# A change to a kernel

A Trainium2 kernel in raw Bass. Each change is traced through the code before it is run; then its result is given, and at the end why.

## The inputs

From the reference program:

~~~python
kernel_name = 'mk_recurrent_d2_jaxref_r8_69b37c'
~~~

The reference program's inputs, by name, type and shape:

~~~text
L0_attn_x: float32 [8, 512, 128]
L0_attn_Wq: float32 [128, 128]
L0_attn_bq: float32 [128]
L0_attn_Wk: float32 [128, 128]
L0_attn_bk: float32 [128]
L0_attn_Wv: float32 [128, 128]
L0_attn_bv: float32 [128]
L0_ffn_gate: float32 [128, 8]
L0_ffn_W1: float32 [8, 128, 256]
L0_ffn_b1: float32 [8, 256]
L0_ffn_W2: float32 [8, 256, 128]
L0_ffn_b2: float32 [8, 128]
L1_attn_norm_w: float32 [128]
L1_attn_in_proj_w: float32 [512, 128]
L1_attn_conv_w: float32 [256, 4]
L1_attn_conv_b: float32 [256]
L1_attn_x_proj_w: float32 [40, 256]
L1_attn_dt_proj_w: float32 [256, 8]
L1_attn_dt_proj_b: float32 [256]
L1_attn_A_log: float32 [256, 16]
L1_attn_D: float32 [256]
L1_attn_out_proj_w: float32 [128, 256]
L1_ffn_centroids: float32 [8, 128]
L1_ffn_gamma: float32 [8, 128]
L1_ffn_beta: float32 [8, 128]
L1_ffn_W1: float32 [8, 512, 128]
L1_ffn_b1: float32 [8, 512]
L1_ffn_W2: float32 [8, 128, 512]
L1_ffn_b2: float32 [8, 128]
~~~

## The kernel

This version passes the check below. Parts that the changes do not touch are left out, as marked.

~~~python
from contextlib import ExitStack
import numpy as np
import concourse.bass as bass
from concourse import mybir
F32 = mybir.dt.float32
BF16 = mybir.dt.bfloat16
I32, U32 = mybir.dt.int32, mybir.dt.uint32
ALU = mybir.AluOpType
# ... lines 9 to 15 stand in the diff
NCH = E * H0 // 128
ST = (T - E) // 128 + E
NG = -(-ST // 4)
HC = H1 // 128
DI, NS, TAPS, RANK = 256, 16, 4, 8
NH = DI // 128
STEPS = NS * NH
# ... lines 23 to 29 stand in the diff
        if c < NCH:
            if c % (NCH // E) == 0:
                out.append(("gb", c // (NCH // E)))
            out.append(("h", c))
        if c >= LAG:
            out.append(("m", c - LAG))
    return out
def tile_steps():
    out = [("xs", 0), ("ld", 1)]
    for j in range(ST + 2):
        if j < ST:
            out.append(("h", j))
        if j % 4 == 1 and j // 4 + 1 < NG:
            k = j // 4 + 1
            out.append(("xs", k))
            if k + 1 < NG:
                out.append(("ld", k + 1))
        if 1 <= j <= ST:
            out.append(("t", j - 1))
# ... lines 49 to 62 stand in the diff
    + at("A", 0.1953, 0.1993, [("b2", 0)]) + at("A", 0.1980, 0.2480, each("p", NT)) + at("A", 0.2783, 0.2883, [("o", 0)])
    + at("A", 0.2180, 0.8074, chunk_steps())
    + at("A", 0.8551, 0.8591, [("silu", 0)]) + at("A", 0.9351, 0.9451, [("ft", 0)])
    + at("H", 0.0400, 0.0500, [("keep", 0)]) + at("H", 0.3100, 0.3200, [("ln1", 0)])
    + at("H", 0.3700, 0.3904, [("x1T", 0), ("hT", 0)]) + at("H", 0.4304, 0.5204, each("xi", NH) + each("z", NH))
    + at("H", 0.5610, 0.5710, [("sc", 0)]) + at("H", 0.6275, 0.6375, [("bc", 0)]) + at("H", 0.6583, 0.6983, each("dl", NH))
    + at("H", 0.7259, 0.7359, [("rk", 0)]) + at("H", 0.7424, 0.7524, [("ln", 0)]) + at("H", 0.7883, 0.8483, each("du", NH))
# ... lines 70 to 82 stand in the diff
def slots(groups):
    return [[(g, s) for t, g, s in PLACES if g in groups and int(t * STEPS) == k] for k in range(STEPS)]
JOBS = {g: [s for gg, s in ORDER if gg == g and (g, s[0]) not in NO_BANK] for g in "AHFC"}
BANK = {}
for _g, _s in ORDER:
    if (_g, _s[0]) not in NO_BANK:
        BANK[_g, _s] = len(BANK) % BANKS
IN_BANK = {g: [[s for s in JOBS[g] if BANK[g, s] == k] for k in range(BANKS)] for g in "AHFC"}
LINKS = {("dve", "A"): 32, ("dve", "H"): 48, ("pool", "A"): 2, ("pool", "H"): 8}
class Batch:
    def __init__(self, eng, reg, plus, products=None):
        self.eng, self.reg, self.plus = eng, reg, plus
# ... lines 95 to 97 left out
    def of(self, k, more=0):
        if self.reg is None:
            return self.plus * k + more
        if k not in self.products:
            self.products[k] = self.eng.snap(self.reg * k)
        return self.products[k] + (self.plus * k + more)
# ... lines 104 to 113 left out
def build(nc, ins, out, xs_dram, ys_dram, kept_dram):
    nc.disable_value_cache = True
    ctx = ExitStack()
    with ctx:
        def sb(name, shape, dt=F32):
            return ctx.enter_context(nc.sbuf_tensor(name, shape, dt))
        def sem(name):
            return ctx.enter_context(nc.semaphore(name))
        hs = sb("hs", [128, 2, H1])
        hsT = sb("hsT", [128, 2, H1])
        W = {"b1r": hs[0:96, 0], "b2r": hs[0:96, 1, 0:D], "before": hs[:, 1, D:D + 128]}
        betaM = hsT[:].rearrange("p a b -> p (a b)")[:, 0:E * 96]
# ... lines 126 to 128 left out
        sel = sb("sel", [96, 32, 128], BF16)
# ... lines 130 to 134 left out
        Aneg = sb("Aneg", [128, NH * NS])
        ident = W["ident"]
# ... lines 137 to 142 left out
        xr = sb("xr", [128, NT, D])
        ot = sb("ot", [128, NT, D])
# ... lines 145 to 161 left out
        cv, ec = prob[:, 0:NH], prob[:, NH:2 * NH]
# ... lines 163 to 175 left out
        gbs = sb("gbs", [128, 2, T])
        hid = sb("hid", [128, 4, T])
        se, g0T = hid[:, 0], hid[:, 1]
# ... lines 179 to 185 left out
        zg = sb("zg", [128, 2, NH, T])
        bc3 = sb("bc3", [96, 2, T], BF16)
        dt8 = sb("dt8", [128, T])
        delta = sb("delta", [128, 2, NH, T])
        du = sb("du", [128, 2, NH, T])
        am = sb("am", [128, NT])
        alpha = sb("alpha", [128, 2, NT])
# ... lines 193 to 199 left out
        posf = sb("posf", [128, NT])
        pos = sb("pos", [128, 2, NT], U32)
        upto = sb("upto", [1, ST, E])
        texf = sb("texf", [1, ST])
# ... lines 204 to 222 stand in the diff
        chain = {k: sem("chain_%s_%s" % k) for k in LINKS}
# ... lines 224 to 232 stand in the diff
        def filled(eng, g, step, b):
            eng.wait_ge(ready[g], b.of(len(JOBS[g]), JOBS[g].index(step) + 1))
        def emptied(eng, g, step, b):
            k = BANK[g, step]
            eng.wait_ge(free[g][k], b.of(len(IN_BANK[g][k]), IN_BANK[g][k].index(step) + 1))
        def bank_free(eng, g, step, it, groups):
# ... lines 239 to 242 left out
            at = run.index((g, step))
            if at:
                gg, s = run[at - 1]
                emptied(eng, gg, s, it + AHEAD[gg])
            else:
                before = jobs_of(groups_of(it.plus - 1) if it.reg is None else "AHF")
# ... lines 249 to 273 stand in the diff
            return ap.rearrange("p (i d) -> p i d", i=NT)
        class Link:
            def __init__(self, eng, who, g, b):
                self.eng, self.key, self.b, self.n = eng, (who, g), b, 0
            def __call__(self, ins):
# ... lines 279 to 281 left out
                self.eng.wait_ge(chain[self.key], self.b.of(LINKS[self.key], self.n))
            def end(self):
                if self.n < LINKS[self.key]:
                    self.eng.sem_inc(chain[self.key], LINKS[self.key] - self.n)
        def run(eng, body, after_first=None, before_scan=None):
# ... lines 287 to 300 left out
        LOADS = {"small": ["ident", "rowsel", "first", "before", "full", "tile_no", "wqT", "wkT", "wvT", "bq", "bk", "bv", "gate"],
# ... lines 302 to 304 left out
                 "ffn1": ["centT", "gammaT", "betaT", "w1f", "b1r", "w2f", "b2r"]}
        @block.sync
        def _(sp):
            def load_x(b):
                n = b.of(1)
                if b.reg is not None:
                    n = nc.s_assert_within(n, 3, NB - 1, skip_runtime_bounds_check_because="the loop ends before the last batch")
# ... lines 312 to 318 stand in the diff
                    if g == "F" and g in groups:
                        b = it
                        tiles_k = min(4, ST - 4 * k)
                        if name == "ld":
                            filled(sp, g, ("xs", k - 1), b)
                            sp.dma_start(xs_in[:, 0:tiles_k], xs_dram[4 * k:4 * k + tiles_k].rearrange("i p d -> p i d")
                                         ).then_inc(sig["xs_ld"], 16)
                        elif name == "st":
# ... lines 327 to 334 stand in the diff
                        sp.wait_ge(sig["x1"], b.of(1))
                        sp.sem_inc(sig["sp_go"], 1)
                        load_x(b)
                    elif g == "H" and g in groups and name == "fetch":
                        b = it + 1
                        if "F" in groups:
                            filled(sp, "F", ("xs", NG - 1), it)
                            sp.sem_inc(sig["sp_go"], 1)
                        sp.wait_ge(sig["put"], b.of(16 * NT, 16 * NT))
                        sp.dma_start(xs_in[:], xs_dram[0:4].rearrange("i p d -> p i d")).then_inc(sig["xs_ld"], 16)
                    elif g == "H" and g in groups and name == "keep":
                        b = it + 1
                        since(sp, sig["xr"], b.of(16, -16))
                        sp.sem_inc(sig["sp_go"], 1)
                        sp.wait_ge(sig["x1"], b.of(1, 1))
                        sp.dma_start(kept_dram[1 - par].rearrange("(i p) d -> p i d", p=128), x_tok[:]
                                     ).then_inc(sig["kept"], 16)
                    elif g == "C" and g in groups and name == "xr":
                        b = it + -1
                        since(sp, sig["ot"], b.of(1))
                        sp.sem_inc(sig["sp_go"], 1)
                        sp.wait_ge(sig["kept"], b.of(16, 16))
                        sp.dma_start(xr[:], kept_dram[1 - par].rearrange("(i p) d -> p i d", p=128)
                                     ).then_inc(sig["xr"], 16)
                    elif g == "C" and g in groups and name == "op":
                        b = it + -1
                        sp.wait_ge(sig["ot"], b.of(1, 1))
                        sp.dma_start(out[b.of(1)].rearrange("(i p) d -> p i d", p=128), ot[:]).then_inc(sig["out"], 16)
            load_x(Batch(sp, None, 0))
            for part, names in LOADS.items():
                for name in names:
                    sp.dma_start(W[name][96:96 + RANK] if name == "dtpT" else W[name][:], ins[name][0]).then_inc(loads[part], 16)
            sp.wait_ge(prep_dve, 1)
            for k in range(NG):
                n = min(4, ST - 4 * k)
                sp.dma_start(xs_dram[4 * k:4 * k + n].rearrange("i p d -> p i d"), fe[:, 0:n]).then_inc(sig["xs_zero"], 16)
            run(sp, body)
            sp.wait_ge(sig["out"], 16 * NB)
        @block.tensor
        def _(pe):
            mm = nc.tensor.matmul
            pe.wait_ge(loads["small"], 16 * len(LOADS["small"]))
            pe.wait_ge(prep_dve, 1)
            def a_step(g, step, it, par, groups):
# ... lines 379 to 424 left out
                elif name == "ft":
                    pe.wait_ge(sig["g0T"], b.of(1, 1))
                    for t in range(NT):
                        last = nc.tensor.transpose(w[:, t * 128:(t + 1) * 128], g0T[:, t * 128:(t + 1) * 128], ident[:])
                elif name == "x1T":
                    pe.wait_ge(sig["xn1"], b.of(1, 1))
                    for t in range(NT):
                        last = nc.tensor.transpose(w[:, t * 128:(t + 1) * 128], xn1_tok[:, par, t], ident[:])
                elif name == "hT":
                    pe.wait_ge(sig["ht"], b.of(1, 1))
# ... lines 435 to 472 left out
                if last is not None and (g, name) not in NO_BANK:
                    last.then_inc(ready[g], 1)
            def expert_step(step, b):
                g = "A"
                name, i = step
                if name == "b2":
# ... lines 479 to 482 left out
                    return mm(facc[:], W["b2a"][:], gTf[:], start=True, stop=False)
                if name == "gb":
                    if i == 0:
                        pe.wait_ge(sig["g_split"], b.of(1, 1))
                    return mm(bank(g, step)[:], sel[:, i], g3[:], start=True, stop=True)
# ... lines 488 to 494 stand in the diff
            expert_of = {}
            def f_step(step, it, par, groups):
                b = it
                g = "F"
# ... lines 499 to 505 left out
                if name == "xs":
                    if i == 0:
                        pe.wait_ge(sig["pos"], b.of(1, 1))
                    pe.wait_ge(sig["xs_ld"], b.of(16 * NG, 16 * (i + 1)))
                    for t in range(min(4, ST - 4 * i)):
                        last = nc.tensor.transpose(w[:, t * 128:(t + 1) * 128], xs_in[:, t], ident[:])
                    last.then_inc(ready[g], 1)
                elif name == "h":
                    if i % 4 == 0:
                        emptied(pe, g, ("xs", i // 4), b)
                    mm(w[:], sel[:, bass.ds(e, 1)].rearrange("p a b -> p (a b)"), b1p[:], start=True, stop=False)
                    mm(w[:], xsT[:, i // 4 % 2, i % 4 * 128:(i % 4 + 1) * 128], W["w1f"][:, bass.ds(e * H1, H1)],
                       start=False, stop=True).then_inc(ready[g], 1)
                elif name == "t":
                    emptied(pe, g, ("h", i), b)
                    for c in range(HC):
                        last = nc.tensor.transpose(w[:, c * 128:(c + 1) * 128], hs[:, i % 2, c * 128:(c + 1) * 128], ident[:])
# ... lines 523 to 544 stand in the diff
                pe.wait_ge(sig["yo"], b.of(1, 1))
                for t in range(NT):
                    for h in range(NH):
                        last = mm(bank("C", ("op", 0))[:, t * 128:(t + 1) * 128], du[:, par, h, t * 128:(t + 1) * 128],
                                  W["woutT"][:, h * 128:(h + 1) * 128], start=(h == 0), stop=(h == NH - 1))
                last.then_inc(ready["C"], 1)
            def do(g, step, it, par, groups):
                if g in "AH":
                    a_step(g, step, it, 1 - par, groups)
                elif g == "F":
                    f_step(step, it, par, groups)
                elif step[0] == "op":
                    project(it, groups)
# ... lines 558 to 563 stand in the diff
                    return
                if it.is_(0):
# ... lines 566 to 582 stand in the diff
                pe.wait_ge(prep_dve, 4)
            run(pe, body, beta_products, weights_wait)
        @block.scalar
        def _(act):
            def go(out, in_, func, **k):
                return nc.scalar.activation(out, in_, func, **k)
            def expert_step(step, b):
                g = "A"
                name, i = step
# ... lines 592 to 599 stand in the diff
                    go(hid[:, i % 4], bank(g, step)[:], ACT.Relu, bias=W["b1a"][:, i:i + 1]
                       ).then_inc(free[g][BANK[g, step]], 1)
            def a_step(g, step, b, par):
                name, i = step
                fr = free[g][BANK[g, step]] if (g, name) not in NO_BANK else None
# ... lines 605 to 607 left out
                elif name == "xT":
                    filled(act, g, step, b)
                    since(act, sig["usedA"], b.of(NCH))
                    go(xnT[:], w[:], ACT.Copy).then_inc(fr, 1)
                elif name == "gl":
                    act.wait_ge(sig["g_in"], b.of(1, 1))
                    go(gp[:], gt[:], ACT.Exp).then_inc(sig["g_exp"], 1)
                elif name == "q":
                    filled(act, g, step, b)
                    go(qT, w[:], ACT.Identity, bias=bqs[:], scale=1.0 / D).then_inc(fr, 1)
                elif name == "k":
                    filled(act, g, step, b)
                    go(kT, w[:], ACT.Identity, bias=W["bk"][:]).then_inc(fr, 1)
                elif name == "s":
                    act.wait_ge(sig["smax"], b.of(NT, i + 1))
                    go(prob[:, i], w[:], ACT.Exp, bias=nmax[:, i:i + 1], accum_out=rsum[:, i:i + 1]).then_inc(fr, 1)
                elif name == "p":
                    filled(act, g, step, b)
                    go(probT[:, i], w[:], ACT.Copy).then_inc(fr, 1)
                elif name == "gT":
                    filled(act, g, step, b)
                    go(gTf[:], w[0:E], ACT.Copy)
                    go(g3[:], w[0:96], ACT.Copy).then_inc(sig["g_hi"], 1)
                elif name == "silu":
                    act.wait_ge(sig["usedA"], b.of(NCH, NCH))
                    go(se, facc[:], ACT.Tanh, scale=0.5).then_inc(sig["siluA_e"], 1)
                elif name == "x1T":
                    filled(act, g, step, b)
                    go(xn1T[:], w[:], ACT.Copy).then_inc(fr, 1)
                elif name == "hT":
                    filled(act, g, step, b)
                    go(hT, w[:], ACT.Copy).then_inc(fr, 1)
                elif name == "xi":
                    filled(act, g, step, b)
                    go(xpad[:, i, TAPS - 1:], w[:], ACT.Copy).then_inc(fr, 1)
                elif name == "z":
                    filled(act, g, step, b)
                    go(zr[:, i], w[:], ACT.Copy, scale=0.5)
                    go(ez[:, i], w[:], ACT.Tanh, scale=0.5).then_inc(fr, 1)
                    act.wait_ge(sig["cv"], b.of(NH, i + 1))
                    go(ec[:, i], cv[:, i], ACT.Tanh).then_inc(sig["ec"], 1)
                elif name == "bc":
                    filled(act, g, step, b)
                    go(dt8[96:96 + RANK], w[96:96 + RANK], ACT.Copy)
                    go(bc3[:, par], w[0:96], ACT.Copy).then_inc(sig["bc_hi"], 1)
                elif name == "sc":
                    act.wait_ge(sig["hot"], b.of(1, 1))
                    go(alpha[:, par], am[:], ACT.Exp, scale=-1.0).then_inc(sig["a_exp"], 1)
                elif name == "dl":
                    filled(act, g, step, b)
                    go(rl[:, i], w[:], ACT.Relu, bias=W["dtb"][:, i:i + 1])
                    go(ab[:, i], w[:], ACT.Abs, bias=W["dtb"][:, i:i + 1]).then_inc(fr, 1)
                    emptied(act, g, step, b)
                    go(ab[:, i], ab[:, i], ACT.Exp, scale=-1.0).then_inc(sig["e_out"], 1)
                elif name == "ln":
                    for h in range(NH):
                        act.wait_ge(sig["e_out"], b.of(NH, h + 1))
                        go(cv[:, h], ab[:, h], ACT.Ln, bias=1.0).then_inc(sig["sp"], 1)
            def f_step(step, b, par):
                g = "F"
                name, i = step
                if (g, name) not in NO_BANK:
# ... lines 670 to 712 stand in the diff
                    a_step(g, step, it + AHEAD[g], 1 - par)
                elif g == "F":
                    f_step(step, it, par)
# ... lines 716 to 733 stand in the diff
                            do(g, step, it, par)
            def decay_rates():
                act.wait_ge(loads["mamba"], 16 * len(LOADS["mamba"]))
                go(Aneg[:], W["alog"][:], ACT.Exp).then_inc(prep_act, 1)
# ... lines 738 to 743 left out
        def _(dve):
# ... lines 745 to 773 left out
            def a_step(g, step, b, par, with_a):
                name, i = step
                fr = free[g][BANK[g, step]] if (g, name) not in NO_BANK else None
# ... lines 777 to 786 left out
                elif name == "v":
                    filled(dve, g, step, b)
                    V.tensor_tensor(v_tok, tiles(w[:]), W["bv"][:].unsqueeze(1).broadcast_to([128, NT, D]), ALU.add
                                    ).then_inc(fr, 1)
# ... lines 791 to 793 left out
                elif name == "gl":
# ... lines 795 to 799 left out
                    dve.sem_inc(fr, 1)
# ... lines 801 to 819 left out
                elif name == "o":
                    filled(dve, g, step, b)
                    since(dve, sig["out"], b.of(16, -32))
# ... lines 823 to 830 stand in the diff
                elif name == "ft":
                    filled(dve, g, step, b)
                    V.scalar_tensor_tensor(tmp, tiles(w[:]), 0.5, s_tok, ALU.mult, ALU.mult).then_inc(fr, 1)
                    emptied(dve, g, step, b)
                    since(dve, sig["kept"], b.of(16))
                    V.tensor_tensor(x_tok[:], x_in[:], tmp, ALU.add).then_inc(sig["x1"], 1)
                elif name == "ln1":
                    if with_a:
                        filled(dve, "A", ("o", 0), b + 1)
                    dve.wait_ge(sig["x1"], b.of(1, 1))
                    moments(g, x_tok, "mean1")
                    dve.wait_ge(sig["rstd1"], b.of(1, 1))
# ... lines 843 to 845 left out
                    last.then_inc(sig["xn1"], 1)
                    dve.wait_ge(sig["xn1"], b.of(1, 1))
                    for t in range(NT):
                        last = V.tensor_scalar(ht_tok[:, t], xn1_tok[:, par, t], rstd2[:, t:t + 1], None, ALU.mult)
                    last.then_inc(sig["ht"], 1)
                    lk[g](V.memset(xpad[:, :, 0:TAPS - 1], 0.0))
                elif name == "xi":
# ... lines 853 to 862 left out
                    last.then_inc(sig["cv"], 1)
                elif name == "z":
                    dve.wait_ge(sig["ec"], b.of(NH, i + 1))
# ... lines 866 to 868 left out
                    V.scalar_tensor_tensor(zg[:, par, i], ez[:, i], 1.0, zr[:, i], ALU.add, ALU.mult
                                           ).then_inc(sig["zg"], 1)
                elif name == "bc":
                    split_rest(g, step, b, bc3[:, par], "bc_hi", "bc3")
                elif name == "sc":
# ... lines 874 to 878 left out
                    dve.wait_ge(sig["a_exp"], b.of(1, 1))
                    lk[g](V.tensor_scalar(alpha[:, par], alpha[:, par], 1.0, None, ALU.add))
                    V.reciprocal(alpha[:, par], alpha[:, par]).then_inc(sig["alpha"], 1)
                elif name == "rk":
# ... lines 883 to 898 left out
                    V.tensor_copy(pos[:, par], posf[:]).then_inc(sig["pos"], 1)
                elif name == "dl":
                    dve.wait_ge(sig["e_out"], b.of(NH, i + 1))
                    lk[g](V.tensor_scalar(ez[:, i], ab[:, i], 1.0, -1.0, ALU.add, ALU.add))
                    lk[g](V.scalar_tensor_tensor(ez[:, i], ez[:, i], -1.0, ab[:, i], ALU.mult, ALU.add))
                    V.tensor_tensor(rl[:, i], rl[:, i], ez[:, i], ALU.add).then_inc(sig["e_kept"], 1)
                elif name == "du" and i == 0:
                    finish_delta(dve, V, lk[g], i, b, par)
            def f_step(step, b, par):
                g = "F"
                name, i = step
                if name == "ft":
                    dve.wait_ge(sig["got"], b.of(16 * NT, 16 * NT))
                    dve.wait_ge(sig["alpha"], b.of(1, 1))
                    for t in range(NT):
                        last = V.scalar_tensor_tensor(fe[:, t], fe[:, t], alpha[:, par, t:t + 1],
                                                      xn1_tok[:, par, t], ALU.mult, ALU.add)
                    last.then_inc(sig["r1"], 1)
                    dve.wait_ge(sig["r1"], b.of(1, 1))
# ... lines 918 to 943 stand in the diff
                    V.tensor_tensor(ot[:], tiles(bank("C", step)[:]), xn1_tok[:, par], ALU.add
                                    ).then_inc(free["C"][BANK["C", step]], 1)
                    emptied(dve, "C", step, b)
                    dve.wait_ge(sig["g1"], b.of(1, 1))
                    V.scalar_tensor_tensor(ot[:], ot[:], 0.5, g1[:], ALU.mult, ALU.mult).then_inc(sig["s1"], 1)
            def do(g, step, it, par, groups):
                if g in "AH":
                    a_step(g, step, it + AHEAD[g], 1 - par, "A" in groups)
                elif g == "F":
                    f_step(step, it, par)
                else:
                    c_step(step, it + -1, 1 - par)
            def body(it, par, groups):
# ... lines 957 to 972 stand in the diff
                            do(g, step, it, par, groups)
                for g in "AH":
                    if g in groups:
                        lk[g].end()
            def prepare():
                def own(ins):
                    own.n += 1
                    ins.then_inc(prep_own, 1)
                    dve.wait_ge(prep_own, own.n)
                own.n = 0
                def split(raw, parts, n):
                    own(V.tensor_copy(parts[:], raw))
                    own(V.tensor_tensor(raw, raw, parts[:], ALU.subtract))
                    V.tensor_copy(parts[32:64], raw[32:64])
                    own(V.tensor_copy(midp[64:96, 0:n], raw[64:96]))
                    own(V.tensor_tensor(parts[64:96], raw[64:96], midp[64:96, 0:n], ALU.subtract))
                dve.wait_ge(prep_pe, 1)
# ... lines 990 to 996 stand in the diff
                dve.wait_ge(prep_act, 1)
# ... lines 998 to 1003 stand in the diff
                dve.wait_ge(loads["ffn1"], 16 * len(LOADS["ffn1"]))
                V.memset(betaM, 0.0).then_inc(prep_memset, 1)
                dve.wait_ge(prep_memset, 1)
# ... lines 1007 to 1020 left out
            V.tensor_copy(before_b[:], W["before"])
            V.tensor_scalar(mask_b[:], ident[:], -(2.0 ** 126), None, ALU.mult).then_inc(prep_dve, 1)
            run(dve, body, after_first, prepare)
        @block.gpsimd
        def _(pool):
            G = nc.gpsimd
            lk = {}
            def a_step(g, step, b, par):
                name, i = step
                if name in ("ln0", "ln1"):
# ... lines 1031 to 1033 left out
                    last = G.tensor_tensor(rstd[:], ve[:], neghalf[:], ALU.pow)
                    if name == "ln0":
                        last.then_inc(sig["rstd0"], 1)
                    else:
                        lk[g](last)
                        lk[g](G.tensor_tensor(q2[:], rstd[:], rstd[:], ALU.mult))
# ... lines 1040 to 1047 stand in the diff
                        if b.is_(0):
                            pool.wait_ge(sig["xs_zero"], 16 * NG)
                        since(pool, sig["xs_ld"], b.of(16 * NG))
                        pool.sem_inc(sig["go"], 1)
                    G.indirect_dma_start(xs_dram.rearrange("i p d -> (i p) d"),
                                         bass.IndirectOffsetOnAxis(pos[:, par, i:i + 1], 0),
                                         xn1_tok[:, par, i], None).then_inc(sig["put"], 16)
                elif name == "du" and i == 1:
                    finish_delta(pool, G, lk[g], i, b, par)
            def f_step(step, b, par):
                g = "F"
                name, i = step
                if name == "get":
                    if i == 0:
                        pool.wait_ge(sig["ys_out"], b.of(16 * NG, 16 * NG))
                        since(pool, sig["g1"], b.of(1))
                        pool.sem_inc(sig["go"], 1)
                    G.indirect_dma_start(fe[:, i], None, ys_dram.rearrange("i p d -> (i p) d"),
                                         bass.IndirectOffsetOnAxis(pos[:, par, i:i + 1], 0)).then_inc(sig["got"], 16)
# ... lines 1067 to 1075 stand in the diff
                elif g == "F":
                    f_step(step, it, par)
                elif step[0] == "op":
                    b = it + -1
                    pool.wait_ge(sig["s1"], b.of(1, 1))
                    pool.wait_ge(sig["xr"], b.of(16, 16))
                    G.tensor_tensor(ot[:], ot[:], xr[:], ALU.add).then_inc(sig["ot"], 1)
            def body(it, par, groups):
                for g in "AH":
                    lk[g] = Link(pool, "pool", g, it + AHEAD[g])
# ... lines 1086 to 1096 stand in the diff
                            do(g, step, it, par)
                for g in "AH":
                    if g in groups:
                        lk[g].end()
            run(pool, body)
def layouts(i):
# ... lines 1103 to 1108 left out
    bc3 = np.concatenate([bcrows] * 3 + [xp[:RANK]], 0).T
# ... lines 1110 to 1134 left out
def kernel(**inputs):
# ... lines 1136 to 1145 left out
    xs_dram, ys_dram = (nc.dram_tensor(n, (ST, 128, D), F32, kind="Internal").ap() for n in ("xs_dram", "ys_dram"))
# ... lines 1147 to 1150 left out
~~~

## The check

Each version is built for the chip and then run in the instruction-level simulator with its race detector on. The run must end, and the outputs must be finite and agree with the reference within bounds. A version can fail by a data race, a semaphore race, a deadlock, NaN or inf, wrong values, a read of memory that it has not written, or a refusal by the build. The simulator fills memory that was never written with NaN and refuses most reads of bytes that still belong to an earlier tile. The race detector takes semaphore waits and drains, with what follows from them, as order. Queue order serves between TensorE's matmuls and transposes, except in the row-tile case below; on another engine it does not order a compute instruction's write after an earlier compute instruction's read, whatever the distance. It also counts as data races, when nothing orders them, two engines on one PSUM bank and 32-partition quadrant, reads included; two matmuls from different row tiles of one tiling mode into one bank and quadrant; and two Pool instructions in which different Q7 cores both read or both write the same 16 partitions, the cores being counted from each operand's start partition. A wait on an engine's compute instruction covers its earlier compute instructions. Most reads of SBUF or PSUM bytes last written under another tensor's name are refused, padding included.

## Change 1, to the kernel above

~~~diff
--- before.py
+++ after.py
@@ -9,7 +9,6 @@
 ACT = mybir.ActivationFunctionType
 AX = mybir.AxisListType
 NB, T, D = 8, 512, 128
-SUM_LAG = 2
 NT = T // 128
 E = 8
 H0, H1 = 256, 512
@@ -23,7 +22,10 @@
 EPS = 1e-5
 PAIRED = 1 + (NB - 3) // 2 * 2
 LAG = 3
-BANKS = 4
+BANKS = 3
+ROT = 2
+DECAYS = 4
+STATES = 4
 def chunk_steps():
     out = []
     for c in range(NCH + LAG):
@@ -49,14 +51,16 @@
         if j >= 2:
             out.append(("y", j - 2))
             if (j - 2) % 4 == 3 or j - 2 == ST - 1:
-                out += [("ye", (j - 2) // 4), ("st", (j - 2) // 4)]
+                out.append(("st", (j - 2) // 4))
     return out
+def group_tiles(k):
+    return range(4 * k, min(4 * k + 4, ST))
 def at(group, start, end, steps):
     return [(start + (end - start) * k / len(steps), group, s) for k, s in enumerate(steps)]
 def each(name, n):
     return [(name, i) for i in range(n)]
 PLACES = (
-    at("C", 0.0000, 0.0040, [("xr", 0)]) + at("C", 0.0000, 0.0040, [("y", 0)]) + at("C", 0.0459, 0.0499, [("op", 0)])
+    at("C", 0.0000, 0.0040, [("xr", 0)]) + at("C", 0.0350, 0.0390, [("y", 0)]) + at("C", 0.0700, 0.0740, [("op", 0)])
     + at("A", 0.0000, 0.0100, [("xin", 0)]) + at("A", 0.0300, 0.0400, [("ln0", 0)]) + at("A", 0.0600, 0.0700, [("xT", 0)])
     + at("A", 0.0700, 0.1100, [("gl", 0), ("q", 0), ("k", 0), ("v", 0)])
     + at("A", 0.0889, 0.1016, [("gate", 0)]) + at("A", 0.1147, 0.1894, each("s", NT)) + at("A", 0.1530, 0.1580, [("gT", 0)])
@@ -70,13 +74,14 @@
     + at("H", 0.7583, 0.8183, each("put", NT))
     + at("H", 0.8983, 0.9083, [("fetch", 0)])
     + at("F", 0.0150, 0.8000, tile_steps())
+    + [(max(0.0, (NH * n - 1.5) / STEPS), "F", ("c", n)) for n in range(NS)]
     + at("F", 0.8600, 0.9142, each("get", NT)) + at("F", 0.9676, 0.9716, [("ft", 0)]) + at("F", 0.9850, 0.9890, [("silu", 0)]))
 PLACES.sort(key=lambda x: x[0])
 ORDER = [(g, s) for _, g, s in PLACES]
 assert ORDER.index(("A", ("gT", 0))) < ORDER.index(("A", ("s", NT - 1)))
 NO_BANK = {("A", k) for k in ("xin", "ln0", "gate", "b2", "m", "silu")} | {
     ("H", k) for k in ("keep", "fetch", "ln1", "ln", "du", "put")} | {("C", "xr"), ("C", "y")} | {
-    ("F", k) for k in ("ld", "y", "ye", "st", "get", "ft", "silu")}
+    ("F", k) for k in ("ld", "st", "get", "ft", "silu")}
 AHEAD = {"A": 2, "H": 1, "F": 0, "C": -1}
 def groups_of(it):
     return "".join(g for g in "AHFC" if 0 <= it + AHEAD[g] < NB)
@@ -204,19 +209,17 @@
         texp = sb("texp", [1, 2, ST], I32)
         xs_in = sb("xs_in", [128, 4, D])
         xsT = sb("xsT", [128, 2, T])
-        ys = sb("ys", [128, 4, D])
+        ys = sb("ys", [128, 8, D])
         fe = sb("fe", [128, NT, D])
-        g1 = ys
-        dA = sb("dA", [128, 2, T])
-        st = sb("st", [128, 4, T])
-        Bs = sb("Bs", [128, 2, T])
+        g1 = ys[:, 0:4]
+        diagD = sb("diagD", [128, NH, 128])
+        dA = sb("dA", [128, DECAYS, T])
+        st = sb("st", [128, STATES, T])
         Cs = sb("Cs", [128, 2, T])
-        y = sb("y", [128, NH, T])
         work = [ctx.enter_context(nc.psum_tensor(f"work{k}", [128, T], F32)) for k in range(BANKS)]
         facc = ctx.enter_context(nc.psum_tensor("facc", [128, T], F32))
-        yps = ctx.enter_context(nc.psum_tensor("yps", [128, T], F32))
-        Bps = ctx.enter_context(nc.psum_tensor("Bps", [128, T], F32))
-        Cps = ctx.enter_context(nc.psum_tensor("Cps", [128, T], F32))
+        rot = [ctx.enter_context(nc.psum_tensor(f"rot{k}", [128, T], F32)) for k in range(ROT)]
+        yacc = ctx.enter_context(nc.psum_tensor("yacc", [128, NH, T], F32))
         loads = {k: sem("load_" + k) for k in ("small", "ffn0", "mamba", "ffn1")}
         ready = {g: sem("ready" + g) for g in "AHFC"}
         free = {g: [sem(f"free{g}{k}") for k in range(BANKS)] for g in "AHFC"}
@@ -224,9 +227,9 @@
         prep_act, prep_pe, prep_dve, prep_own, prep_memset = (sem("prep_" + k) for k in ("act", "pe", "dve", "own", "memset"))
         sig = {n: sem(n) for n in (
             "x_in", "stats", "mean0", "rstd0", "xn0", "smax", "g_in", "g_exp", "g_rep", "g_hi", "g_split", "hot",
-            "siluA_e", "g0T", "x1", "mean1", "rstd1", "xn1", "ht", "cv", "pos", "put", "go", "sp_go", "kept", "xr", "xs_ld", "xs_zero", "ye", "ys_out", "got", "ec", "u", "zg", "bc_hi", "bc3",
-            "e_out", "sp", "e_kept", "du0", "du1", "gated_dve", "gated_pool", "usedA", "usedF", "a_exp", "alpha", "r1", "siluF_e",
-            "g1", "B_in", "C_in", "B_out", "C_out", "dA", "dBu0", "dBu1", "scan", "P", "y_sum", "yo", "s1", "ot", "out")}
+            "siluA_e", "g0T", "x1", "mean1", "rstd1", "xn1", "ht", "cv", "pos", "put", "go", "sp_go", "kept", "xr", "xs_ld", "xs_zero", "ys_out", "got", "ec", "u", "zg", "bc_hi", "bc3",
+            "e_out", "sp", "e_kept", "du0", "du1", "gated", "usedA", "a_exp", "alpha", "r1", "siluF_e",
+            "g1", "B_in", "dA", "dBu", "scan", "P", "y_sum", "yo", "s1", "ot", "out")}
         def since(eng, semaphore, value):
             if not isinstance(value, int) or value > 0:
                 eng.wait_ge(semaphore, value)
@@ -249,25 +252,11 @@
                 if before:
                     gg, s = before[-1]
                     emptied(eng, gg, s, it + (AHEAD[gg] - 1))
-        gated = (sig["gated_dve"], sig["gated_pool"])
-        def gate_hidden(eng, vector, i, b):
-            emptied(eng, "A", ("h", i), b)
-            emptied(eng, "A", ("gb", i // (NCH // E)), b)
-            vector.tensor_tensor(hid[:, i % 4], hid[:, i % 4], gbs[:, i // (NCH // E) % 2], ALU.mult
-                                 ).then_inc(gated[i % 2], 1)
         def finish_delta(eng, vector, link, h, b, par):
             eng.wait_ge(sig["e_kept"], b.of(NH, h + 1))
             eng.wait_ge(sig["sp"], b.of(NH, h + 1))
             link(vector.tensor_tensor(delta[:, par, h], rl[:, h], cv[:, h], ALU.add))
             vector.tensor_tensor(du[:, par, h], delta[:, par, h], u[:, par, h], ALU.mult).then_inc(sig["du%d" % h], 1)
-        dBu = (sig["dBu0"], sig["dBu1"])
-        def scan_input(eng, vector, s, b, par):
-            n, h = divmod(s, NH)
-            if n == 0:
-                eng.wait_ge(sig["du%d" % h], b.of(1, 1))
-            eng.wait_ge(sig["B_out"], b.of(NS, n + 1))
-            since(eng, sig["y_sum"], b.of(STEPS, s - 3))
-            vector.tensor_tensor(st[:, s % 4], Bs[:, n % 2], du[:, par, h], ALU.mult).then_inc(dBu[h], 1)
         def bank(g, step):
             return work[BANK[g, step]]
         def tiles(ap):
@@ -312,7 +301,7 @@
                 sp.dma_start(x_in[:], ins["x"][0][n].rearrange("(i p) d -> p i d", p=128)
                              ).then_inc(sig["x_in"], 16)
             def body(it, par, groups):
-                for k in (NG, 16, 16 * NG, 16 * NT, len(JOBS["F"])):
+                for k in {1, 16, 16 * NG, 16 * NT, len(JOBS["F"])} | {len(x) for x in IN_BANK["F"]}:
                     it.of(k)
                 for g, step in ORDER:
                     name, k = step
@@ -327,8 +316,10 @@
                             if k == 0:
                                 since(sp, sig["got"], b.of(16 * NT))
                                 sp.sem_inc(sig["sp_go"], 1)
-                            sp.wait_ge(sig["ye"], b.of(NG, k + 1))
-                            sp.dma_start(ys_dram[4 * k:4 * k + tiles_k].rearrange("i p d -> p i d"), ys[:, 0:tiles_k]
+                            for i in group_tiles(k):
+                                emptied(sp, g, ("y", i), b)
+                            c = 4 * (k % 2)
+                            sp.dma_start(ys_dram[4 * k:4 * k + tiles_k].rearrange("i p d -> p i d"), ys[:, c:c + tiles_k]
                                          ).then_inc(sig["ys_out"], 16)
                     elif g == "A" and g in groups and name == "xin" and not it.is_(-2):
                         b = it + 2
@@ -488,7 +479,7 @@
                 if name == "h":
                     return mm(bank(g, step)[:], W["w1a"][:, i * 128:(i + 1) * 128], xnT[:], start=True, stop=True)
                 if name == "m":
-                    pe.wait_ge(gated[i % 2], b.of(NCH // 2, i // 2 + 1))
+                    pe.wait_ge(sig["gated"], b.of(NCH, i + 1))
                     return mm(facc[:], W["w2a"][:, i * 128:(i + 1) * 128], hid[:, i % 4],
                               start=False, stop=(i == NCH - 1)).then_inc(sig["usedA"], 1)
             f_par = [0]
@@ -523,22 +514,29 @@
                     last.then_inc(ready[g], 1)
                 elif name == "y":
                     emptied(pe, g, ("t", i), b)
-                    if i % 4 == 0:
-                        since(pe, sig["ye"], b.of(NG, i // 4))
                     e = expert_of[i]
-                    r = yps[:, i % 4 * 128:(i % 4 + 1) * 128]
+                    r = w[:, 0:D]
                     mm(r, sel[:, bass.ds(e, 1)].rearrange("p a b -> p (a b)"), b2p[:], start=True, stop=False)
                     for c in range(HC):
                         last = mm(r, hsT[:, i % 2, c * 128:(c + 1) * 128], W["w2f"][:, bass.ds(e * H1 + c * 128, 128)],
                                   start=False, stop=(c == HC - 1))
-                    last.then_inc(sig["usedF"], 1)
-            def spread(n, b, par):
+                    last.then_inc(ready[g], 1)
+                elif name == "c":
+                    if i == 0:
+                        pe.wait_ge(sig["bc3"], b.of(1, 1))
+                    mm(w[:], sel[:, NS + i], bc3[:, par], start=True, stop=True).then_inc(ready[g], 1)
+            def spread(s, b, par):
+                if s == 0:
+                    pe.wait_ge(sig["bc3"], b.of(1, 1))
+                since(pe, sig["scan"], b.of(STEPS, s - ROT + 1))
+                mm(rot[s % ROT][:], sel[:, s // NH], bc3[:, par], start=True, stop=True).then_inc(sig["B_in"], 1)
+            def add_state(s, b, par):
+                n, h = divmod(s, NH)
                 if n == 0:
-                    pe.wait_ge(sig["bc3"], b.of(1, 1))
-                since(pe, sig["B_out"], b.of(NS, n))
-                mm(Bps[:], sel[:, n], bc3[:, par], start=True, stop=True).then_inc(sig["B_in"], 1)
-                since(pe, sig["C_out"], b.of(NS, n))
-                mm(Cps[:], sel[:, NS + n], bc3[:, par], start=True, stop=True).then_inc(sig["C_in"], 1)
+                    since(pe, sig["yo"], b.of(1))
+                    mm(yacc[:, h], diagD[:, h], u[:, par, h], start=True, stop=False)
+                pe.wait_ge(sig["P"], b.of(STEPS, s + 1))
+                mm(yacc[:, h], ident[:], st[:, s % STATES], start=False, stop=(n == NS - 1)).then_inc(sig["y_sum"], 1)
             def project(it, groups):
                 b, par = it + -1, 1 - f_par[0]
                 bank_free(pe, "C", ("op", 0), it, groups)
@@ -558,6 +556,9 @@
             def body(it, par, groups):
                 f_par[0] = par
                 if "F" not in groups:
+                    if "C" in groups:
+                        for s in range(STEPS - 2, STEPS):
+                            add_state(s, it + -1, 1 - par)
                     for g, step in ORDER:
                         if g in groups:
                             do(g, step, it, par, groups)
@@ -566,17 +567,21 @@
                     spread(0, it, par)
                 deal = slots(groups)
                 for s in range(STEPS):
+                    if s + 1 < STEPS:
+                        spread(s + 1, it, par)
+                    if s >= 2:
+                        add_state(s - 2, it, par)
+                    elif "C" in groups:
+                        add_state(STEPS - 2 + s, it + -1, 1 - par)
                     for g, step in deal[s]:
                         do(g, step, it, par, groups)
-                    if s % NH == 0 and s // NH + 1 < NS:
-                        spread(s // NH + 1, it, par)
-                    elif s == STEPS - NH and "H" in groups:
-                        spread(0, it + 1, 1 - par)
+                if "H" in groups:
+                    spread(0, it + 1, 1 - par)
             def beta_products():
                 pe.wait_ge(loads["ffn1"], 16 * len(LOADS["ffn1"]))
                 pe.wait_ge(prep_dve, 3)
                 for e in range(E):
-                    last = mm(yps[0:96], betaM[:, e * 96:(e + 1) * 96], W["w1f"][:, e * H1:(e + 1) * H1],
+                    last = mm(yacc[0:96, 0], betaM[:, e * 96:(e + 1) * 96], W["w1f"][:, e * H1:(e + 1) * H1],
                               start=(e == 0), stop=(e == E - 1))
                 last.then_inc(prep_pe, 1)
             def weights_wait():
@@ -592,8 +597,7 @@
                 per = NCH // E
                 filled(act, g, step, b)
                 if name == "gb":
-                    for s in gated:
-                        since(act, s, b.of(NCH // 2, (i - 1) * per // 2 if i >= 2 else 0))
+                    since(act, sig["gated"], b.of(NCH, (i - 1) * per if i >= 2 else 0))
                     go(gbs[:, i % 2], bank(g, step)[:], ACT.Copy).then_inc(free[g][BANK[g, step]], 1)
                 else:
                     since(act, sig["usedA"], b.of(NCH, i - 3 if i >= 4 else 0))
@@ -670,43 +674,30 @@
                     filled(act, g, step, b)
                     w, fr = bank(g, step), free[g][BANK[g, step]]
                 if name == "xs":
-                    if i == 0:
-                        since(act, ready[g], b.of(len(JOBS[g])))
-                    elif i >= 2:
-                        filled(act, g, ("h", 4 * i - 5), b)
                     n = min(4, ST - 4 * i) * 128
                     go(xsT[:, i % 2, 0:n], w[:, 0:n], ACT.Copy).then_inc(fr, 1)
                 elif name == "h":
-                    if i >= 2:
-                        filled(act, g, ("t", i - 2), b)
                     go(hs[:, i % 2], w[:], ACT.Relu).then_inc(fr, 1)
                 elif name == "t":
-                    since(act, sig["usedF"], b.of(ST, i - 1 if i >= 2 else 0))
                     go(hsT[:, i % 2], w[:], ACT.Copy).then_inc(fr, 1)
-                elif name == "ye":
-                    act.wait_ge(sig["usedF"], b.of(ST, min(4 * i + 4, ST)))
-                    since(act, sig["ys_out"], b.of(16 * NG, 16 * i))
+                elif name == "y":
+                    if i % 4 == 0:
+                        since(act, sig["ys_out"], b.of(16 * NG, 16 * (i // 4 - 1) if i >= 8 else 0))
                     if i == 0:
                         since(act, sig["s1"], b.of(1))
-                    n = min(4, ST - 4 * i)
-                    go(ys[:, 0:n], tiles(yps[:])[:, 0:n], ACT.Copy).then_inc(sig["ye"], 1)
+                    go(ys[:, i % 8], w[:, 0:D], ACT.Copy).then_inc(fr, 1)
+                elif name == "c":
+                    since(act, sig["P"], b.of(STEPS, NH * (i - 1)))
+                    go(Cs[:, i % 2], w[:], ACT.Copy).then_inc(fr, 1)
                 elif name == "silu":
                     act.wait_ge(sig["r1"], b.of(1, 1))
                     go(g1[:], fe[:], ACT.Tanh, scale=0.5).then_inc(sig["siluF_e"], 1)
-            def copy_bc(n, b):
-                act.wait_ge(sig["B_in"], b.of(NS, n + 1))
-                for h in range(NH):
-                    since(act, dBu[h], b.of(NS, n - 1))
-                go(Bs[:, n % 2], Bps[:], ACT.Copy).then_inc(sig["B_out"], 1)
-                act.wait_ge(sig["C_in"], b.of(NS, n + 1))
-                since(act, sig["P"], b.of(STEPS, NH * (n - 1)))
-                go(Cs[:, n % 2], Cps[:], ACT.Copy).then_inc(sig["C_out"], 1)
             def decay(s, b, par):
                 n, h = divmod(s, NH)
                 if n == 0:
                     act.wait_ge(sig["du%d" % h], b.of(1, 1))
-                since(act, sig["scan"], b.of(STEPS, s - 1))
-                go(dA[:, s % 2], delta[:, par, h], ACT.Exp, scale=Aneg[:, h * NS + n:h * NS + n + 1]
+                since(act, sig["scan"], b.of(STEPS, s - DECAYS + 1))
+                go(dA[:, s % DECAYS], delta[:, par, h], ACT.Exp, scale=Aneg[:, h * NS + n:h * NS + n + 1]
                    ).then_inc(sig["dA"], 1)
             def do(g, step, it, par):
                 if g in "AH":
@@ -716,18 +707,16 @@
             def body(it, par, groups):
                 if "F" in groups:
                     if it.is_(0):
-                        copy_bc(0, it)
-                    decay(0, it, par)
+                        decay(0, it, par)
+                        decay(1, it, par)
                     deal = slots(groups)
                     for s in range(STEPS):
-                        if s + 1 < STEPS:
-                            decay(s + 1, it, par)
+                        if s + 2 < STEPS:
+                            decay(s + 2, it, par)
+                        elif "H" in groups:
+                            decay(s + 2 - STEPS, it + 1, 1 - par)
                         for g, step in deal[s]:
                             do(g, step, it, par)
-                        if s % NH == 0 and s // NH + 1 < NS:
-                            copy_bc(s // NH + 1, it)
-                        elif s == STEPS - NH and "H" in groups:
-                            copy_bc(0, it + 1)
                 else:
                     for g, step in ORDER:
                         if g in groups:
@@ -823,8 +812,6 @@
                     lk[g](V.reciprocal(rs[:], rsum[:]))
                     V.tensor_tensor(s_tok, tiles(w[:]), rs[:].unsqueeze(2).broadcast_to([128, NT, D]), ALU.mult
                                     ).then_inc(fr, 1)
-                elif name == "h" and i % 2 == 0:
-                    gate_hidden(dve, V, i, b)
                 elif name == "silu":
                     dve.wait_ge(sig["siluA_e"], b.of(1, 1))
                     V.scalar_tensor_tensor(g0T, se, 1.0, facc[:], ALU.add, ALU.mult).then_inc(sig["g0T"], 1)
@@ -918,26 +905,22 @@
                 elif name == "silu":
                     dve.wait_ge(sig["siluF_e"], b.of(1, 1))
                     V.scalar_tensor_tensor(g1[:], g1[:], 1.0, fe[:], ALU.add, ALU.mult).then_inc(sig["g1"], 1)
+            def scan_input(s, b, par):
+                n, h = divmod(s, NH)
+                if n == 0:
+                    dve.wait_ge(sig["du%d" % h], b.of(1, 1))
+                dve.wait_ge(sig["B_in"], b.of(STEPS, s + 1))
+                V.tensor_tensor(rot[s % ROT][:], rot[s % ROT][:], du[:, par, h], ALU.mult).then_inc(sig["dBu"], 1)
             def scan(s, b):
                 dve.wait_ge(sig["dA"], b.of(STEPS, s + 1))
-                dve.wait_ge(dBu[s % NH], b.of(NS, s // NH + 1))
-                V.tensor_tensor_scan(st[:, s % 4], dA[:, s % 2], st[:, s % 4], 0.0, ALU.mult, ALU.add
+                dve.wait_ge(sig["dBu"], b.of(STEPS, s + 1))
+                since(dve, sig["y_sum"], b.of(STEPS, s - STATES + 1))
+                V.tensor_tensor_scan(st[:, s % STATES], dA[:, s % DECAYS], rot[s % ROT][:], 0.0, ALU.mult, ALU.add
                                      ).then_inc(sig["scan"], 1)
-            def add_state(s, b, par):
-                n, h = divmod(s, NH)
-                dve.wait_ge(sig["P"], b.of(STEPS, s + 1))
-                if n == 0:
-                    V.scalar_tensor_tensor(y[:, h], u[:, par, h], W["dskip"][:, h:h + 1], st[:, s % 4],
-                                           ALU.mult, ALU.add).then_inc(sig["y_sum"], 1)
-                else:
-                    dve.wait_ge(sig["y_sum"], b.of(STEPS, s - 1))
-                    V.tensor_tensor(y[:, h], y[:, h], st[:, s % 4], ALU.add).then_inc(sig["y_sum"], 1)
             def c_step(step, b, par):
                 if step[0] == "y":
-                    for s in range(STEPS - SUM_LAG, STEPS):
-                        add_state(s, b, par)
                     dve.wait_ge(sig["y_sum"], b.of(STEPS, STEPS))
-                    V.tensor_tensor(du[:, par], y[:], zg[:, par], ALU.mult).then_inc(sig["yo"], 1)
+                    V.tensor_tensor(du[:, par], yacc[:], zg[:, par], ALU.mult).then_inc(sig["yo"], 1)
                 elif step[0] == "op":
                     filled(dve, "C", step, b)
                     since(dve, sig["out"], b.of(16))
@@ -957,16 +940,12 @@
                 for g in "AH":
                     lk[g] = Link(dve, "dve", g, it + AHEAD[g])
                 if "F" in groups:
-                    scan_input(dve, V, 0, it, par)
                     deal = slots(groups)
                     for s in range(STEPS):
-                        scan(s, it)
-                        if s >= SUM_LAG:
-                            add_state(s - SUM_LAG, it, par)
+                        scan_input(s, it, par)
                         for g, step in deal[s]:
                             do(g, step, it, par, groups)
-                        if s % NH == 1 and s + 1 < STEPS:
-                            scan_input(dve, V, s + 1, it, par)
+                        scan(s, it)
                 else:
                     for g, step in ORDER:
                         if g in groups:
@@ -990,7 +969,7 @@
                 for e in range(E):
                     V.tensor_scalar(W["w1f"][:, e * H1:(e + 1) * H1], W["w1f"][:, e * H1:(e + 1) * H1],
                                     W["gammaT"][:, e:e + 1], None, ALU.mult)
-                own(V.tensor_tensor(W["b1r"], yps[0:96], W["b1r"], ALU.add))
+                own(V.tensor_tensor(W["b1r"], yacc[0:96, 0], W["b1r"], ALU.add))
                 split(W["b1r"], b1p, H1)
                 split(W["b2r"], b2p, D)
                 dve.sem_inc(prep_dve, 1)
@@ -998,6 +977,8 @@
                 V.tensor_scalar(Aneg[:], Aneg[:], -1.0, None, ALU.mult).then_inc(prep_dve, 1)
             def after_first():
                 dve.wait_ge(loads["mamba"], 16 * len(LOADS["mamba"]))
+                for h in range(NH):
+                    V.tensor_scalar(diagD[:, h], ident[:], W["dskip"][:, h:h + 1], None, ALU.mult)
                 V.tensor_scalar(W["conv_w"][:], W["conv_w"][:], 0.5, None, ALU.mult)
                 V.tensor_scalar(W["conv_b"][:], W["conv_b"][:], 0.5, None, ALU.mult)
                 V.tensor_scalar(W["winT"][:], W["winT"][:], W["norm_w"][:], None, ALU.mult).then_inc(prep_dve, 1)
@@ -1040,8 +1021,11 @@
                         lk[g](G.tensor_tensor(q2[:], q2[:], mv[:, :, 1], ALU.mult))
                         lk[g](G.tensor_tensor(q2[:], q2[:], eps[:], ALU.add))
                         G.tensor_tensor(rstd2[:], q2[:], neghalf[:], ALU.pow).then_inc(sig["rstd1"], 1)
-                elif name == "h" and i % 2 == 1:
-                    gate_hidden(pool, G, i, b)
+                elif name == "h":
+                    emptied(pool, "A", ("h", i), b)
+                    emptied(pool, "A", ("gb", i // (NCH // E)), b)
+                    G.tensor_tensor(hid[:, i % 4], hid[:, i % 4], gbs[:, i // (NCH // E) % 2], ALU.mult
+                                    ).then_inc(sig["gated"], 1)
                 elif name == "put":
                     if i == 0:
                         pool.wait_ge(sig["pos"], b.of(1, 1))
@@ -1067,9 +1051,9 @@
             def times_c(s, b):
                 n, h = divmod(s, NH)
                 if h == 0:
-                    pool.wait_ge(sig["C_out"], b.of(NS, n + 1))
+                    emptied(pool, "F", ("c", n), b)
                 pool.wait_ge(sig["scan"], b.of(STEPS, s + 1))
-                G.tensor_tensor(st[:, s % 4], st[:, s % 4], Cs[:, n % 2], ALU.mult).then_inc(sig["P"], 1)
+                G.tensor_tensor(st[:, s % STATES], st[:, s % STATES], Cs[:, n % 2], ALU.mult).then_inc(sig["P"], 1)
             def do(g, step, it, par):
                 if g in "AH":
                     a_step(g, step, it + AHEAD[g], 1 - par)
@@ -1086,11 +1070,11 @@
                 if "F" in groups:
                     deal = slots(groups)
                     for s in range(STEPS):
-                        if s % NH == 0:
-                            scan_input(pool, G, s + 1, it, par)
-                        times_c(s, it)
+                        if s:
+                            times_c(s - 1, it)
                         for g, step in deal[s]:
                             do(g, step, it, par)
+                    times_c(STEPS - 1, it)
                 else:
                     for g, step in ORDER:
                         if g in groups:
~~~

### Trace

1. Hunks in order.
- Constants: SUM_LAG goes; BANKS 4→3, ROT=2, DECAYS=4, STATES=4.
- tile_steps drops "ye"; group_tiles is added; C "y" and "op" move later; F gains ("c", n). "y" and "c" now take work banks.
- Buffers: ys has 8 slots, g1 = ys[:, 0:4], diagD is new, dA has 4 slots, Bs and y go. PSUM: rot[2] and yacc replace yps, Bps, Cps.
- Semaphores: ye, usedF, B_out, C_in, C_out, dBu0/1 and the two gated ones go; gated and dBu come.
- SP: "st" waits on each y and uses half of ys. PE: "y" and "c" use banks, spread runs per step, add_state is a matmul.
- ACT: WAR waits removed, "y" and "c" copies added, decay runs two ahead. DVE: scan_input in PSUM. Pool: all gating, times_c one step behind.

2. Space. PSUM: work 3, facc 1, rot 2, yacc [128, 2, 512] fp32 = 4096 bytes = 2 banks; the total is 8, which fits. SBUF per partition: −4096 (Bs) −4096 (y) +2048 (ys) +1024 (diagD) +4096 (dA) = −1024. It shrinks.

3. Operands. `V.tensor_tensor(rot, rot, du)` has one PSUM input, the scan takes dA from SBUF and rot from PSUM, and the yacc product has one PSUM input. The Trainium skill's PSUM page allows at most one PSUM tensor input on VectorE, so these are legal. Pool's operands are hid, gbs, st and Cs, all SBUF.

4. Does diagD exist before PE reads it? after_first writes it after the "mamba" load wait and before `W["winT"]...then_inc(prep_dve, 1)`. PE does `pe.wait_ge(prep_dve, 4)` in weights_wait, which covers earlier DVE work. u is read before the P wait, but spread(0) has already waited for bc3, which descends from u. The beta use of yacc[0:96, 0] is read by DVE before the increment to prep_dve that PE waits for. These close.

5. rot ring. spread(s) waits scan ≥ 32b + s − 1, so scans 0..s−2 are done; rot[s%2] was last used by scan s−2. s=2 needs scan 0; s=31 needs scan 29; s=0 of the next batch needs 32b−1, meaning scan 30, the last user of rot[0]. DVE then waits B_in s+1, multiplies in place, and scan waits dBu s+1. While DVE is on one bank, PE writes the other. No bank conflict appears.

6. st and yacc. scan(s) waits y_sum ≥ s−3, so add_state 0..s−4 is done, the last reader of st[s%4]. add_state waits P s+1; times_c waits scan s+1. For yacc, each h owns a bank; n=0 starts with start=True after `since(pe, sig["yo"], b.of(1))`, and the DVE read waits y_sum 32. Ordered both ways.

7. Progress. PE slot s: spread(s+1) needs scan(s−1); add_state(s−2) needs times_c(s−2), issued at Pool slot s−1. DVE scan(s) needs add_state(s−4), at PE slot s−2. C "y" lands in DVE slot int(1.12)=1 and needs add_state(31) of the previous batch, at PE slot 1 after spread(2), which needs only scan(0). add_state(0) at PE slot 2 then has yo. "c" n lands in slot 2n−2 and its ACT copy needs times_c(2n−3), first thing in Pool slot 2n−2. The last body runs add_state(30), (31) explicitly. No cycle is found; part of bank_free is left out.

8. dA, Cs and gating. decay(s) waits scan ≥ s−3, so scan s−4 has released dA[s%4]; at the boundary 32b−3 means scan 28, correct for slot 0. Cs: "c" i waits P 2(i−1), clearing n=i−2. gated is now one Pool counter: m i waits i+1, and gb i waits (i−1)*per. Each count has a single incrementing engine in order.

9. Removed ACT waits. Are xsT, hs and hsT still protected? For xs 2, ready[F] at xs 2 covers h 0..3, since xs 2 is placed after h 5. For h i, t(i−2) comes at j=i−1, ahead of h i at j=i. For t i at j=i+1, y(i−2) comes at j=i. PE completes in order and all these jobs share ready[F], so the `filled` wait of the job itself covers the removed ones.

10. ys ring and ys_out. ST = 504//128 + 8 = 11, NG = 3, groups 0–3, 4–7, 8–10. Slots: group 2 reuses slots 0–2 and `c = 4 * (k % 2)` gives 0; indices agree. ACT "y": at i=0 and i=4 the wait is b.of(48, 0), all of the previous batch. At i=8: `since(act, sig["ys_out"], b.of(16 * NG, 16 * (i // 4 - 1) if i >= 8 else 0))` = 48b+16.

11. Which increments can meet 48b+16? SP issues st(0) once y0..y3 are emptied and st(1) once y4..y7 are emptied. Each is `.then_inc(sig["ys_out"], 16)`. y4's wait asks for 48b only, so ACT proceeds through y7 without st(0) having finished. SP does not wait on ys_out between st(0) and st(1) either: its waits there are `emptied(sp, g, ("y", i), b)`, and `got` only at k=0. So both DMAs can be in flight when ACT sits at y8.

12. Is the shared queue an order? The Trainium skill's DMA page says completion is not FIFO per issuing engine, that each DMA's +16 arrives as separate engine increments, and that two DMAs in flight on one semaphore can satisfy a wait before the first has landed. Thus 48b+16 can be reached by part of st(0) plus part of st(1), and ACT may overwrite ys[:, 0] while st(0) still reads it. In the old code "ye" i waited for 16·i and st(i) waited for "ye" i, so no later DMA was in flight at that wait. The double buffering removes that.

13. Other partial DMA waits: PE's xs_ld 16(i+1) stays safe, since ld k waits for xs k−1, which waited for the earlier load. Pool's ys_out wait is the full 48, and y0 of the next batch waits for the full 48. Only y8 is exposed.

14. Weighing. PSUM rings, state reuse and progress close. The open fault is the y8 wait on ys_out with two unordered DMA increments; it arises in the first batch and the program order allows it on every run. The data overlap on ys[:, 0:3] is its consequence. A semaphore race is expected to be reported first.

Verdict before the run: it fails with a semaphore race (chance of passing: 12 in 100).

### Result

The version failed with a semaphore race.

~~~text
SemaphoreRace: Activation (I-10281) waits for semaphore $157 ys_out >= 16, which can be met by SP (I-114) (incremented it to 16) and also by SP (I-119) (incremented it to 32): on hardware the wait may pass after either.
~~~

## Trying a fix

Steps 11 and 12 of the trace found this fault: `ys_out >= 16` is the wait of y8, I-114 is st(0) and I-119 is st(1), both in batch 0. The repair makes SP wait for the earlier store before issuing the next, which leaves the eight-slot `ys` and every count unchanged.

~~~diff
--- before.py
+++ after.py
@@ -317,4 +317,6 @@
                                 since(sp, sig["got"], b.of(16 * NT))
                                 sp.sem_inc(sig["sp_go"], 1)
+                            else:
+                                sp.wait_ge(sig["ys_out"], b.of(16 * NG, 16 * k))
                             for i in group_tiles(k):
                                 emptied(sp, g, ("y", i), b)
~~~

st(1) is now issued only after st(0) has brought `ys_out` to 48b + 16, and st(2) only after 48b + 32, so every increment that y8 does not count follows the one it counts. SP waits only for stores it has already issued, so no cycle arises, and no space or semaphore is added. ACT can still fill one half during the other's store. The remaining risk is a second fault hidden behind the first, likely in bank order, where `bank_free` is partly left out. Chance of passing: 77 in 100.

The patched version passed the check.

The run confirms that ordering the stores removes the race; the patched version was not run on a chip. The patch cures the fault but orders more than needed: y8 needs only st(1) held for st(0), while the `else` also holds st(2) for st(1), which no partial wait requires. It gives up overlap between stores of one batch and holds back SP's later work; filling one half during the other's store remains.

## Why change 1 failed

The deciding rule is on the Trainium skill's DMA page: two DMAs in flight on one semaphore can fill a wait early. Where a wait counts a DMA's increment, an increment that it does not count is safe only when ordered after the wait or after the increments counted.

Before the change, "ye" i waited for the earlier stores and st(i) waited for "ye" i, so the stores came one at a time.

A chip is at risk: y 8 could overwrite `ys[:, 0]` while st(0) still reads it (not run).

The trace in hindsight. The forecast was right, and steps 10 to 12 decided it.

Step 4 leans on left-out lines for the order of the `prep_dve` increments, and step 7 on the left-out part of `bank_free`. The patched version keeps the printed lines of both and passed, so those doubts settle for the check. No second fault was named.

To carry over. When a staging buffer filled by an engine and stored by DMA goes from one half to two, check whether a wait for an intermediate count of the stores' shared semaphore can now run with a later store in flight that was issued without waiting for the counted stores to finish; if so, that count no longer says which store finished. A later store issued only after the counted ones have finished does no harm to the wait, as `st(1)` in the patched version shows.
